# A change to a kernel

A Trainium2 kernel in raw Bass for eight cores. Each change is traced through the code before it is run; then its result is given, and at the end why.

## The inputs

From the reference program:

~~~python
kernel_name = 'mk_conv_seq_d2_conv_nhwc256_r4_4aea4e'
~~~

The reference program's inputs, by name, type and shape, before any split over the cores:

~~~text
x: float32 [32, 56, 56, 64]
L0_conv_kernel: float32 [3, 3, 64]
L1_conv_afno_w1: float32 [2, 16, 4, 32]
L1_conv_afno_b1: float32 [2, 16, 32]
L1_conv_afno_w2: float32 [2, 16, 32, 4]
L1_conv_afno_b2: float32 [2, 16, 4]
L1_conv_wq: float32 [64, 64]
L1_conv_bq: float32 [64]
L1_conv_wk: float32 [64, 64]
L1_conv_bk: float32 [64]
L1_conv_wv: float32 [64, 64]
L1_conv_bv: float32 [64]
L1_conv_lnk_g: float32 [8, 8]
L1_conv_lnk_b: float32 [8, 8]
L1_conv_lnv_g: float32 [8, 8]
L1_conv_lnv_b: float32 [8, 8]
L1_conv_wo: float32 [64, 64]
L1_conv_bo: float32 [64]
L1_conv_w_up: float32 [512, 64]
L1_conv_b_up: float32 [512]
L1_conv_w_down: float32 [64, 512]
L1_conv_b_down: float32 [64]
L1_conv_n1_g: float32 [64]
L1_conv_n1_b: float32 [64]
L1_conv_n2_g: float32 [64]
L1_conv_n2_b: float32 [64]
L1_conv_n3_g: float32 [64]
L1_conv_n3_b: float32 [64]
~~~

## The kernel

This version passes the check below. Parts that the changes do not touch are left out, as marked.

~~~python
from contextlib import ExitStack
import numpy as np
# ... lines 3 to 9 stand in the diff
B, H, W, C = 32, 56, 56, 64
CORES = 8
BC = B // CORES
PAIRS = BC // 2
TOK = H * W
KW = W // 2 + 1
FREQ = KW * H
NB, EXP, HEADS = 16, 8, 8
BS, DH = C // NB, C // HEADS
HID = BS * EXP
RELU_DVE = [(1, 3, 5, 7)] * 8
FF = C * EXP
EPS, LAM = 1e-5, 0.01
P = 128
BANK = 512
T2 = 2 * W
NT = H // 2
CH = 8 * W
NCH = TOK // CH
QUARTERS = [(0, 7), (7, 7), (14, 7), (21, 8)]
KW_JOBS = [j for k, n in QUARTERS for j in ((k, 4), (k + 4, n - 4))]
assert sum(n for _, n in QUARTERS) == KW
STEPS = [(n, b) for n in range(len(QUARTERS)) for b in range(2)]
HC = 2 * NB * HID // P
ROW_TILES = P // 32
CHUNK_OF = [2 * (j % ROW_TILES) + j // ROW_TILES for j in range(HC)]
ST_BANKS = [(len(STEPS) * HC + g) % 6 for g in range(6)] + [6, 7]
UC = FF // P
KV_JOBS = NT // 2
KV_AHEAD, KV_LAG = 6, 6
# ... lines 40 to 51 stand in the diff
VALUES_DVE = tuple(range(0, KV_JOBS, 3)) + (KV_JOBS - 1,)
NEXT_TAPS = (1, 2, 2, 2, 1, 0, 0)
ZW = KW * 2
DW = 2 * ZW
KP = (KW + 1) // 2
HS = 64
TAPS = [(dy, dx) for dy in range(3) for dx in range(3) if (dy, dx) != (1, 1)]
def constants():
    def angle(a, b, n):
        return 2 * np.pi * ((np.outer(a, b)) % n) / n
    k_w, k_h, pos = np.arange(KW), np.arange(H), np.arange(W)
# ... lines 63 to 82 left out
    sign = np.tile([[1.0], [-1.0]], (C, 1))
    same_image = np.kron(np.eye(2), np.ones((C, C)))
    centre = np.eye(P) - same_image / C
    same_head = np.kron(np.eye(P // DH), np.ones((DH, DH)))
    def sum_to_first(n):
        rest, first = np.eye(n), np.zeros((n, n))
        rest[0, 1:], rest[0, 0], first[:, 0] = -1, 0, 1
        return rest, first
    head_rest, head_first = (np.kron(np.eye(P // DH), m) for m in sum_to_first(DH))
    image_rest, image_first = (np.kron(np.eye(2), m) for m in sum_to_first(C))
# ... lines 93 to 99 left out
def laid_out(w):
    f = np.float32
    out = {}
    def pair_col(v):
        return np.tile(np.asarray(v).reshape(C), 2).reshape(P, 1)
    def pair_diag(m):
        z = np.zeros((P, P), f)
        z[:C, :C] = m
        z[C:, C:] = m
# ... lines 109 to 113 left out
    l1 = np.zeros((C, 2, 2, 2, 2, HID), f)
    l2 = np.zeros((2, 2, HID, HC, 2, 16), f)
    for n in range(NB):
        c, blk = n // 2, n % 2
        rows = slice(n * BS, (n + 1) * BS)
        cols = slice(n * BS - (c // 2) * 16, (n + 1) * BS - (c // 2) * 16)
# ... lines 120 to 135 left out
    for n in ("lnk_g", "lnk_b"):
        out["r_" + n] = np.broadcast_to(np.tile(np.asarray(w["L1_conv_" + n]).reshape(C), 2), (P, P))
    w_up, w_down = np.asarray(w["L1_conv_w_up"]), np.asarray(w["L1_conv_w_down"])
    out["w_up"] = np.tile(w_up.T, (2, 1))
    out["b_up"] = np.asarray(w["L1_conv_b_up"]).reshape(UC, P).T
    out["w_down"] = w_down.T.reshape(UC, P, C).transpose(1, 0, 2).reshape(P, UC * C)
    out["w_n3_b0"] = np.concatenate([np.asarray(w["L1_conv_n3_b"]), np.zeros(C, f)]).reshape(P, 1)
    return {n: np.ascontiguousarray(v, dtype=f) for n, v in out.items()}
GROUPS = {
    "first": ("k_eye", "k_eye32", "w_conv", "w_cols", "k_centre", "k_dft_w"),
# ... lines 146 to 150 left out
def packed(arrays):
    joined, places = {}, {}
    for group, names in GROUPS.items():
        at, parts = 0, []
        for n in names:
            a = arrays[n]
            parts.append(np.concatenate([a, np.zeros((P - a.shape[0], a.shape[1]), a.dtype)]))
            places[n] = (group, at, a.shape)
            at += a.shape[1]
# ... lines 160 to 162 left out
def build(nc, x, out, groups, places):
    ctx = ExitStack()
    with ctx:
        def sb(name, shape, dt=F32):
            return ctx.enter_context(nc.sbuf_tensor(name, shape, dt))
        stored = ctx.enter_context(nc.semaphore("stored"))
        sems = []
        def sem(name):
            s = ctx.enter_context(nc.semaphore(name))
            sems.append(s)
            return s
        big = sb("big", [P, 2 * 2 * UC * CH])
        used = groups["prep"].shape[1]
        group_sb = {"first": sb("first_w", list(groups["first"].shape)), "kept": sb("kept_w", list(groups["kept"].shape)),
                    "prep": big[:, 0:used]}
        wt = {n: group_sb[group][0:shape[0], at:at + shape[1]] for n, (group, at, shape) in places.items()}
        eye = wt["k_eye"]
        v_fix, v_first, wo_c, rest_g, k_sel, v_sel, o_sel = (big[:, used + n * P:used + (n + 1) * P] for n in range(7))
        kv_c = big[:, used + 7 * P:used + 9 * P]
        l1_w = sb("l1_w", [P, 2 * P])
        up_w = sb("up_w", [P, FF])
        col = {n: wt["w_cols"][:, i:i + 1] for i, n in enumerate(
            ["n1_g", "n1_b", "n2_g", "n2_b", "n3_g", "n3_b", "bq", "bk", "bv", "bo", "lnv_g", "lnv_b", "b_down"])}
        kv_w = sb("kv_w", [P, 2 * P])
        wo_v, wq_g, gc = sb("wo_v", [P, P]), sb("wq_g", [P, P]), sb("gc", [P, P])
        cb0, qb = sb("cb0", [P, 1]), sb("qb", [P, 1])
        y_b = sb("y_b", [P, 1])
        kvb_col = sb("kvb_col", [P, 2])
        up_b = sb("up_b", [P, UC])
        shrink_lo, over_b = sb("shrink_lo", [P, 1]), sb("over_b", [P, 1])
        dc_b, dc_s = sb("dc_b", [P, 1]), sb("dc_s", [P, 1])
        xin = sb("xin", [P, TOK])
        x1 = sb("x1", [P, TOK])
        flat = sb("flat", [P, H * ZW])
        zw = flat[:, :].rearrange("p (k h r) -> p k h r", h=H, r=2)
        x3 = flat[:, 0:TOK]
        tk = sb("tk", [P, 2 * KP * P])
        tk_tile = tk[:, :].rearrange("p (t c) -> p t c", c=P)
        tk_part = tk[:, :].rearrange("p (k r c) -> p k r c", k=KP, c=P)
        parts = sb("parts", [P, 4 * FREQ])
        f_sb = parts[:, 0:2 * FREQ]
        f_mov = parts[:, 2 * FREQ:4 * FREQ].rearrange("p (b f) -> p b f", f=FREQ)
        ostage = sb("ostage", [P, TOK])
        diag = ostage[:, 0:(len(TAPS) + 1) * 32]
        u_sb = sb("u_sb", [P, U_SLOTS, CH])
# ... lines 208 to 213 stand in the diff
            "p (n c) -> p n c", c=BANK)
        vhat = sb("vhat", [P, 3, 2, P])
        khat = sb("khat", [P, 3, 2, P + 2])
        sx = sb("sx", [P, 2 * KW * HS])
        spec = sx[:, :].rearrange("p (b k h) -> p b k h", b=2, h=HS)
        vw = sx[:, 0:2 * FREQ].rearrange("p (h k r) -> p h k r", h=H, r=2)
        sq = sb("sq", [P, 2, BANK])
        over = sq
        ln_sum, ln_std, ln_rstd = (sb("ln_" + n, [P, NT * 2]) for n in ("sum", "std", "rstd"))
# ... lines 223 to 229 stand in the diff
        ps = ctx.enter_context(nc.psum_tensor("ps", [P, 8, BANK], F32))
        first_in, mid_in, top_in, low_in, prep_in, kept_in, x1_in = (
            sem(n) for n in ("first_in", "mid_in", "top_in", "low_in", "prep_in", "kept_in", "x1_in"))
        diag_out, conv_mm, conv_act, tap_out, conv_pool = (
            sem(n) for n in ("diag_out", "conv_mm", "conv_act", "tap_out", "conv_pool"))
        eps_set, w_mm, w_act, w_sel, w_sign, w_fold_mm = (
            sem(n) for n in ("eps_set", "w_mm", "w_act", "w_sel", "w_sign", "w_fold_mm"))
        ones_out = sem("ones_out")
        x_in, conv_done = sem("x_in"), sem("conv_done")
        ln1_mm, ln1_out, ln1_sq, ln1_sum, ln1_std, ln1_rstd, x_norm = (
            sem(n) for n in ("ln1_mm", "ln1_out", "ln1_sq", "ln1_sum", "ln1_std", "ln1_rstd", "x_norm"))
        dw_mm, dw_out, dc_in, zw_ready, zt_mm, zt_act, zt_dve, dh_mm, f_act, f_dve = (
            sem(n) for n in ("dw_mm", "dw_out", "dc_in", "zw_ready", "zt_mm", "zt_act", "zt_dve", "dh_mm", "f_act", "f_dve"))
        v_dve, v_pool = sem("v_dve"), sem("v_pool")
        m_in = [sem(f"m_in{n}") for n in range(len(QUARTERS))]
        l1_mm, relu_act, relu_dve, l2_mm, over_out, spec_out = (
            sem(n) for n in ("l1_mm", "relu_act", "relu_dve", "l2_mm", "over_out", "spec_out"))
        st_mm, st_act, st_dve, ih_mm, v_out, vt_mm, vt_act, vt_dve, iw_mm, x2_out = (
            sem(n) for n in ("st_mm", "st_act", "st_dve", "ih_mm", "v_out", "vt_mm", "vt_act", "vt_dve", "iw_mm", "x2_out"))
        ln2_mm, ln2_sq, ln2_sum, ln2_std, ln2_rstd, ln2_out, x3_mm, x3_out = (
            sem(n) for n in ("ln2_mm", "ln2_sq", "ln2_sum", "ln2_std", "ln2_rstd", "ln2_out", "x3_mm", "x3_out"))
        kv_mm, kc_out, kv_sqd, kv_summed, kv_stdd, kv_rstdd, k_hat, kv_acc = (
# ... lines 252 to 259 stand in the diff
        assert len(all_sems) == len(sems)
        def bank(b, n, parts=P):
            return ps[0:parts, b, 0:n]
        def quarter(n):
            k, m = QUARTERS[n]
            return slice(k * H, (k + m) * H)
        def st_pairs(g):
            return range(2 * g, min(2 * g + 2, KP))
        def moved(b, ri, cols):
            return f_mov[ri:P:2, b, cols], f_sb[b * C:(b + 1) * C, ri * FREQ + cols.start:ri * FREQ + cols.stop]
        def frequencies(g):
            first, n = KW_JOBS[g]
            return (f_sb.rearrange("p (r k h) -> p k r h", r=2, h=H)[:, first:first + n],
                    bank(g, n * T2).rearrange("p (k r h) -> p k r h", r=2, h=H))
        def wait_values(eng, t):
            on_dve = sum(job <= t for job in VALUES_DVE)
# ... lines 276 to 279 left out
        def norm_values(eng, t, done):
            src, by = head_tiles(t, 1)
            eng.tensor_tensor(vhat[0:T2, t % 3, :, :].rearrange("p s (h d) -> p s h d", d=DH)[:, :, :, 1:],
                              src[:, :, :, 1:], by.broadcast_to([T2, 2, P // DH, DH - 1]), ALU.mult)\
               .then_inc(done, 1)
# ... lines 285 to 299 left out
        def wait_hid_slot(eng, step, half):
            if step >= 2:
                eng.wait_ge(l2_mm, 2 * (step - 2) + half + 1)
        def wait_relu(eng, job):
            step, c = divmod(job, HC)
# ... lines 305 to 307 left out
            else:
                eng.wait_ge(relu_act, job + 1 - on_dve)
        def wait_u(eng, c):
            if c < U_ACT:
                eng.wait_ge(u_act, c + 1)
            else:
                eng.wait_ge(u_dve, c + 1 - U_ACT)
        def wait_u_slot(eng, c):
            if c >= U_SLOTS:
                eng.wait_ge(up_mm, 2 * UC * (c - U_SLOTS + 1))
                eng.wait_ge(res_out, c - U_SLOTS + 1)
        def wait_shared(eng, even, odd, job):
            if job % 2 == 0:
                eng.wait_ge(even, job // 2 + 1)
            else:
                eng.wait_ge(odd, job // 2 + 1)
# ... lines 324 to 329 left out
        def taps_from(row):
            all_pixels = TAPS.index((0, 1) if row else (2, 1))
            return [all_pixels] + [t for t in range(len(TAPS)) if t != all_pixels]
        def tap_regions(i, row, n):
            (r0, r1, c0, c1), src = tap_area(taps_from(row)[i], row, n)
            to, image = (a[:, :].rearrange("p (h w) -> p h w", w=W)[:, r0:r1, c0:c1] for a in (x1, xin))
            assert i or (r0, r1, c0, c1) == (row, row + n, 0, W)
            return to, to if i else image, src
# ... lines 338 to 343 left out
        def conv_tap(dve, i, row, n):
            to, before, src = tap_regions(i, row, n)
            dve.scalar_tensor_tensor(to, src, tap_weight(i, row), before, ALU.mult, ALU.add).then_inc(conv_done, 1)
        def squares_sum(dve, g, squares, summed):
            dve.tensor_reduce(ln_sum[0:T2, g * 8:(g + 1) * 8], squares.rearrange("p (n c) -> p n c", c=C), AX_X, ALU.add)\
               .then_inc(summed, 1)
        def deviations(act, first, last, done):
            at = slice(first * 8, last * 8)
            act.activation(ln_std[0:T2, at], ln_sum[0:T2, at], ACT.Sqrt, bias=eps[0:T2, :]).then_inc(done, 1)
        def inverses(dve, first, last, done):
            at = slice(first * 8, last * 8)
            dve.reciprocal(ln_rstd[0:T2, at], ln_std[0:T2, at]).then_inc(done, 1)
# ... lines 356 to 369 left out
        def ln1_square(act, g):
# ... lines 371 to 373 left out
            act.activation(sq[0:T2, g % 2, :], bank(NEXT_BANKS[g % 2], BANK, T2), ACT.Square, scale=C ** -0.5)\
                .then_inc(ln1_sq, 1)
        def ln1_squares_sum(dve, g):
            dve.wait_ge(ln1_sq, g + 1)
            dve.tensor_copy(tk[0:T2, g * BANK:(g + 1) * BANK], bank(NEXT_BANKS[g % 2], BANK, T2)).then_inc(ln1_out, 1)
            squares_sum(dve, g, sq[0:T2, g % 2, :], ln1_sum)
        def ln1_norm(dve, g):
            tiles = tk[0:T2, g * BANK:(g + 1) * BANK].rearrange("p (n c) -> p n c", c=C)
            dve.wait_ge(ln1_out, g + 1)
            dve.tensor_tensor(tiles, tiles, ln_rstd[0:T2, g * 8:(g + 1) * 8].unsqueeze(2).broadcast_to([T2, 8, C]),
                              ALU.mult).then_inc(x_norm, 1)
# ... lines 385 to 393 left out
        def row_transform_copy(act, g):
            act.wait_ge(dw_mm, g + 1)
            act.activation(zw[:, :, 8 * g:8 * g + 8, :].rearrange("p k h r -> p h k r"),
                           bank(DW_BANKS[g % 5], 4 * DW).rearrange("p (h k r) -> p h k r", h=8, r=2), ACT.Copy,
                           scale=col["n1_g"]).then_inc(dw_out, 1)
# ... lines 399 to 401 left out
        POOL_ROWS = (48, 8)
# ... lines 403 to 416 left out
        with nc.Block() as block:
            @block.sync
            def _(sp):
                sp.dma_start(group_sb["first"][:, :], groups["first"]).then_inc(first_in, 16)
                for row, n, arrived in X_PARTS:
                    at = slice(row * W, (row + n) * W)
                    sp.dma_start(xin[:, at], x[0, :, at]).then_inc(arrived, 16)
# ... lines 424 to 430 left out
            def _(pool):
                pool.memset(eps[:, :], EPS).then_inc(eps_set, 1)
# ... lines 433 to 439 left out
                for t in range(len(TAPS)):
# ... lines 441 to 443 left out
                    to, before, _ = tap_regions(t, *POOL_ROWS)
                    pool.tensor_tensor(to, before, tap_product(t, *POOL_ROWS, product_place(t)), ALU.add).then_inc(conv_pool, 1)
# ... lines 446 to 451 left out
            def _(pe):
                def conv_taps():
                    for t in range(-1, len(TAPS)):
                        for c in range(4):
# ... lines 456 to 462 left out
                            for r in range(4):
                                lanes = slice(32 * r, 32 * r + 32)
                                to = ps[32 * c:32 * c + 32, r, 0:CH].rearrange("p (h w) -> p h w", w=W)[:, r0:r1, c0:c1]
# ... lines 466 to 495 left out
                def folded_weights():
                    pe.wait_ge(w_sel, 2)
                    pe.wait_ge(dw_out, LN1_BANKS.index(FOLD_BANK) + 1)
# ... lines 499 to 523 left out
            def _(act):
                act.wait_ge(eps_set, 1)
                act.activation(ln_std[:, 0:1], eps[:, :], ACT.Sqrt)
                def conv_copy(r):
                    act.wait_ge(conv_mm, 1)
                    act.activation(conv_place(r), bank(r, CH), ACT.Copy).then_inc(conv_act, 1)
# ... lines 530 to 538 left out
                def spectrum_copy(i):
                    act.wait_ge(dw_mm, i + 1)
                    h = 8 * LN1_ORDER[i]
                    act.activation(zw[:, :, h:h + 8, :].rearrange("p k h r -> p h k r"),
                                   bank(LN1_BANKS[i], 4 * DW).rearrange("p (h k r) -> p h k r", h=8, r=2), ACT.Copy,
                                   scale=col["n1_g"]).then_inc(dw_out, 1)
# ... lines 545 to 588 left out
                for t in range(len(TAPS)):
                    _, _, src = tap_regions(t, *POOL_ROWS)
                    act.activation(tap_product(t, *POOL_ROWS, product_place(t)), src, ACT.Copy,
                                   scale=tap_weight(t, POOL_ROWS[0])).then_inc(tap_out, 1)
# ... lines 593 to 624 left out
            def _(dve):
# ... lines 626 to 639 left out
                dve.tensor_tensor(diag[:, 32:].rearrange("p (t c) -> p t c", c=32),
                                  wt["k_eye32"].unsqueeze(1).broadcast_to([P, len(TAPS), 32]),
                                  wt["w_conv"].unsqueeze(2).broadcast_to([P, len(TAPS), 32]), ALU.mult).then_inc(diag_out, 1)
# ... lines 643 to 665 left out
        for pair in range(PAIRS):
            final = pair == PAIRS - 1
            with nc.Block() as block:
                @block.sync
                def _(sp):
# ... lines 671 to 678 left out
                    for c, n in STORES:
                        at = slice(c * CH, (c + n) * CH)
                        sp.wait_ge(o_out, c + n)
                        sp.dma_start(out[pair, :, at], ostage[:, at]).then_inc(stored, 16)
                @block.tensor
                def _(pe):
# ... lines 685 to 694 left out
                    def layer1(step, sub):
# ... lines 696 to 699 left out
                        for g in range(ROW_TILES):
                            job = step * HC + sub * ROW_TILES + g
                            if job < 6:
                                wait_shared(pe, f_act, f_dve, job)
                            else:
                                wait_relu(pe, job - 6)
# ... lines 706 to 708 left out
                    def layer2(step, half):
# ... lines 710 to 714 left out
                        for last in (2, 3):
                            wait_relu(pe, step * HC + half * ROW_TILES + last)
                        for q in range(ROW_TILES):
                            j = half * ROW_TILES + q
                            c = CHUNK_OF[j]
                            mm = pe.matmul(ps[32 * q:32 * q + 32, 6 + step % 2, 0:cols],
                                           wt["w_l2"][:, c * 32:(c + 1) * 32], f_hid[:, step % 2, j, 0:cols],
                                           start=(half == 0), stop=(half == 1))
                        mm.then_inc(l2_mm, 1)
                    def spectrum_transposes(g):
                        if g < 6:
                            job = len(STEPS) * HC - 6 + g
                            wait_relu(pe, job)
                            last = min(max(2 * k + 1 for k in st_pairs(g)), KW - 1)
                            pe.wait_ge(spec_out, max(i + 1 for i, (n, _) in enumerate(STEPS) if QUARTERS[n][0] <= last))
                        else:
                            pe.wait_ge(spec_out, len(STEPS))
                        for k in st_pairs(g):
                            n = pair_rows(k)
                            for b in range(2):
                                o, at = ((k % 2) * 2 + b) * P, (b * KW + 2 * k) * HS
                                mm = pe.transpose(ps[0:n, ST_BANKS[g], o:o + P], sx[:, at:at + n], eye[:, :])
# ... lines 737 to 750 left out
                    for part in range(4):
                        wait_shared(pe, st_act, st_dve, 2 * part)
                        wait_shared(pe, st_act, st_dve, 2 * part + 1)
                        last = [ks[-1] for _, ks, _ in inverse_banks(part)]
                        for i in range(4):
                            for ri, name in enumerate(("k_idft_re", "k_idft_im")):
                                for odd in range(2):
                                    k = 8 * part + 2 * i + odd
                                    if k < KW:
                                        rows = slice(odd * HS, odd * HS + H)
# ... lines 761 to 763 left out
                                        if ri == 1 and k in last:
                                            mm.then_inc(ih_mm, 1)
                    pe.wait_ge(v_out, 8)
                    for g in range(NT // 4):
# ... lines 768 to 771 left out
                    def kv(t):
                        pe.wait_ge(x3_out, min(t + 1, NCH))
                        if t >= 6:
                            pe.wait_ge(kc_out, t - 5)
                        for s in range(2):
                            at = (2 * t + s) * T2
                            mm = pe.matmul(ps[0:T2, t % 6, s * 2 * P:(s + 1) * 2 * P], x3[:, at:at + T2],
                                           kv_w[:, :], start=True, stop=True)
                        mm.then_inc(kv_mm, 1)
                    def keep_busy(n):
                        for _ in range(n):
                            pe.matmul(bank(7, 2 * P), wt["k_centre"][:, :], wt["w_down"][:, 0:2 * P], start=True, stop=True)
                    def kv_products(t):
                        pe.wait_ge(k_hat, t + 1)
                        wait_values(pe, t)
                        for s in range(2):
                            mm = pe.matmul(bank(6, P + 2), vhat[0:T2, t % 3, s, :], khat[0:T2, t % 3, s, :],
                                           start=(t == 0 and s == 0), stop=(t == KV_JOBS - 1 and s == 1))
                        mm.then_inc(kv_acc, 1)
                    for t in range(NT // 4 + 5):
                        if t < NT // 4:
# ... lines 793 to 797 left out
                        if 2 <= t < NT // 4 + 2:
                            g = t - 2
                            pe.wait_ge(x2_out, g + 1)
                            for s in range(4):
                                at = (4 * g + s) * T2
                                mm = pe.matmul(ps[0:T2, g, s * P:(s + 1) * P], x1[:, at:at + T2],
# ... lines 804 to 815 left out
                    for t in range(KV_AHEAD, KV_JOBS + KV_LAG):
                        if t < KV_JOBS:
                            kv(t)
                        if t >= KV_LAG:
                            kv_products(t - KV_LAG)
                        if t >= KV_JOBS:
                            keep_busy(1)
                    keep_busy(1)
                    pe.wait_ge(kvt_ready, 1)
                    pe.matmul(bank(0, P), kvt[:, :], wo_v[:, :], start=True, stop=True).then_inc(t1_mm, 1)
                    keep_busy(1)
                    pe.wait_ge(t1_out, 1)
# ... lines 828 to 834 stand in the diff
                            mm = pe.transpose(ps[:, XT_BANK, s * T2:(s + 1) * T2], tk_tile[0:T2, 4 * c + s, :],
                                              eye[0:T2, 0:T2])
                        mm.then_inc(ut_mm, 1)
                    pe.wait_ge(mix_ready, 1)
                    for g in range(NT // 4):
                        for s in range(4):
# ... lines 841 to 856 stand in the diff
                                wait_u(pe, c)
                            rows = slice(b * C, (b + 1) * C)
                            pe.matmul(bank(UP_BANKS[job], CH), up_w[rows, u * P:(u + 1) * P], u_sb[rows, c % U_SLOTS, :],
                                      start=True, stop=True).then_inc(up_mm, 1)
                    def down(c, u):
                        pe.wait_ge(gelu_out, 2 * UC * c + 2 * u + 2)
                        if u == 0 and DOWN_BANKS[c] == XT_BANK:
                            wait_u(pe, NCH - 1)
# ... lines 865 to 871 stand in the diff
                            mm = pe.matmul(ps[b * C:(b + 1) * C, DOWN_BANKS[c], 0:CH],
                                           wt["w_down"][:, u * C:(u + 1) * C], m_hid[:, c % 2, 2 * u + b, :],
# ... lines 874 to 880 stand in the diff
                                up(c, (2 * u, 2 * u + 1))
                            if half == 0 and c + 1 < NCH:
                                u_transposes(c + 1)
                            if (c, half) == (LN1_FROM, 0) and not final:
                                pe.wait_ge(ln3_out, NT // 4)
# ... lines 886 to 892 stand in the diff
                        down(NCH - 1, u)
                    if not final:
                        pe.wait_ge(gelu_out, NCH * 2 * UC)
                        pe.wait_ge(o_out, LN1_FROM)
                        for g in range(NT // 4):
                            row_transform(pe, g)
                @block.scalar
                def _(act):
                    for g in range(0, 8, 2):
                        first, n = KW_JOBS[g]
                        act.wait_ge(zt_mm, g + 1)
                        act.activation(tk_tile[0:T2, first:first + n, :],
                                       bank(g, n * P, T2).rearrange("p (k c) -> p k c", c=P), ACT.Copy).then_inc(zt_act, 1)
                    for g in range(0, 8, 2):
# ... lines 907 to 909 left out
                        act.activation(*frequencies(g), ACT.Copy).then_inc(f_act, 1)
                    def hidden(step, half):
                        cols = QUARTERS[STEPS[step][0]][1] * H
                        wait_hid_slot(act, step, half)
                        for c in range(half * ROW_TILES, (half + 1) * ROW_TILES):
                            if c not in RELU_DVE[step]:
                                job = step * HC + c
                                act.wait_ge(l1_mm, job + 1)
                                act.activation(f_hid[:, step % 2, c, 0:cols], bank(job % 6, cols), ACT.Relu,
                                               bias=wt["b_l1"][:, CHUNK_OF[c]:CHUNK_OF[c] + 1]).then_inc(relu_act, 1)
                    def above(step):
# ... lines 921 to 924 left out
                        act.activation(over[:, step % 2, 0:cols], bank(6 + step % 2, cols), ACT.Relu,
                                       bias=over_b[:, :]).then_inc(over_out, 1)
                    def spectrum_copies(g):
                        act.wait_ge(st_mm, g + 1)
                        for k in st_pairs(g):
                            cp = act.activation(*st_copy(k), ACT.Copy)
# ... lines 931 to 940 left out
                    for g in range(0, NT // 4, 2):
                        act.wait_ge(vt_mm, g + 1)
                        act.activation(tk[0:DW, g * BANK:(g + 1) * BANK], bank(g, BANK, DW), ACT.Copy).then_inc(vt_act, 1)
                    def kv_square(t):
# ... lines 945 to 947 left out
                        act.activation(kv_sq[0:T2, t % 4, :], bank(t % 6, BANK, T2), ACT.Square, scale=DH ** -0.5)\
                            .then_inc(kv_sqd, 1)
                    def kv_copy(t):
# ... lines 951 to 953 left out
                        act.activation(kc[0:T2, t % 6, :], bank(t % 6, BANK, T2), ACT.Copy).then_inc(kc_out, 1)
                    def kv_deviation(t):
# ... lines 956 to 958 left out
                        act.activation(kv_std[0:T2, t % 2, :], kv_sum[0:T2, t % 2, :], ACT.Sqrt, bias=eps[0:T2, :])\
                            .then_inc(kv_stdd, 1)
                    for t in range(NT // 4 + 3):
                        if t < NT // 4:
# ... lines 963 to 965 left out
                            act.activation(sq[0:T2, t % 2, :], bank(t, BANK, T2), ACT.Square, scale=C ** -0.5).then_inc(ln2_sq, 1)
                        if 1 <= t <= NT // 4:
                            act.wait_ge(ln2_sum, t)
                            deviations(act, t - 1, t, ln2_std)
                        if t >= 3:
                            g = t - 3
                            act.wait_ge(x3_mm, g + 1)
                            act.activation(x3[:, g * CH:(g + 1) * CH], bank(g, CH), ACT.Copy).then_inc(x3_out, 1)
                        if t >= 6:
                            kv_square(t - 6)
                            kv_copy(t - 6)
                        if t >= 8:
                            kv_deviation(t - 8)
                    for t in range(2, KV_JOBS):
                        if t + 2 < KV_JOBS:
                            kv_square(t + 2)
                        kv_deviation(t)
                        if t + 2 < KV_JOBS:
# ... lines 984 to 1005 stand in the diff
                            job = c * 2 * UC + j
# ... lines 1007 to 1014 stand in the diff
                    if not final:
                        act.wait_ge(ln1_sum, NT // 4)
                        deviations(act, 0, NT // 4, ln1_std)
                        for g in range(NT // 4):
                            row_transform_copy(act, g)
                @block.vector
                def _(dve):
                    for g in range(1, 8, 2):
                        first, n = KW_JOBS[g]
                        dve.wait_ge(zt_mm, g + 1)
                        dve.tensor_copy(tk_tile[0:T2, first:first + n, :],
                                        bank(g, n * P, T2).rearrange("p (k c) -> p k c", c=P)).then_inc(zt_dve, 1)
                    dve.wait_ge(dh_mm, 1)
                    dve.tensor_scalar(ps[:, 0, 0:1], ps[:, 0, 0:1], dc_s[:, :], None, ALU.add).then_inc(dc_in, 1)
# ... lines 1029 to 1032 left out
                    dve.tensor_scalar(zw[:, 0, :, 0], zw[:, 0, :, 0], dc_b[:, :], None, ALU.add).then_inc(zw_ready, 1)
                    def hidden(step, half):
                        cols = QUARTERS[STEPS[step][0]][1] * H
                        wait_hid_slot(dve, step, half)
                        for c in range(half * ROW_TILES, (half + 1) * ROW_TILES):
                            if c in RELU_DVE[step]:
                                job = step * HC + c
                                dve.wait_ge(l1_mm, job + 1)
                                dve.tensor_scalar(f_hid[:, step % 2, c, 0:cols], bank(job % 6, cols),
                                                  wt["b_l1"][:, CHUNK_OF[c]:CHUNK_OF[c] + 1], 0.0, ALU.add, ALU.max)\
                                   .then_inc(relu_dve, 1)
                    def shrink(step):
                        n, b = STEPS[step]
                        first, count = QUARTERS[n]
                        src, above = (a.rearrange("p (k h) -> p k h", h=H) for a in (
                            bank(6 + step % 2, count * H), over[:, step % 2, 0:count * H]))
                        dve.wait_ge(over_out, step + 1)
                        dve.scalar_tensor_tensor(spec[:, b, first:first + count, 0:H], src, shrink_lo[:, :], above,
# ... lines 1051 to 1066 left out
                    for part in range(4):
                        for i, (_, ks, held) in enumerate(inverse_banks(part)):
                            at = slice(ks[0], ks[-1] + 1, 2)
                            rows = vw[:, :, at, :].rearrange("p h k r -> p k h r")
                            dve.wait_ge(ih_mm, 2 * part + i + 1)
                            dve.tensor_tensor(rows, bank(held, len(ks) * T2).rearrange("p (k h r) -> p k h r", h=H, r=2),
                                              zw[:, at, :, :], ALU.add).then_inc(v_out, 1)
                    for g in range(1, NT // 4, 2):
                        dve.wait_ge(vt_mm, g + 1)
                        dve.tensor_copy(tk[0:DW, g * BANK:(g + 1) * BANK], bank(g, BANK, DW)).then_inc(vt_dve, 1)
                    def kv_squares_sum(t):
# ... lines 1078 to 1080 left out
                        dve.tensor_reduce(kv_sum[0:T2, t % 2, :],
                                          kv_sq[0:T2, t % 4, :].rearrange("p (n c) -> p n c", c=DH), AX_X, ALU.add)\
# ... lines 1083 to 1095 left out
                    for t in range(NT // 4 + 3):
                        if t < NT // 4:
                            at = slice(t * CH, (t + 1) * CH)
                            dve.wait_ge(iw_mm, t + 1)
                            dve.tensor_tensor(x1[:, at], bank(t, CH), x1[:, at], ALU.add).then_inc(x2_out, 1)
                        if 2 <= t < NT // 4 + 2:
                            a = t - 2
                            dve.wait_ge(ln2_sq, a + 1)
                            squares_sum(dve, a, sq[0:T2, a % 2, :], ln2_sum)
                        if t >= 3:
                            g = t - 3
                            dve.wait_ge(ln2_std, g + 1)
                            inverses(dve, g, g + 1, ln2_rstd)
                            dve.wait_ge(ln2_rstd, g + 1)
                            dve.tensor_tensor(
                                tk[0:T2, g * BANK:(g + 1) * BANK].rearrange("p (n c) -> p n c", c=C)[:, :, 1:],
                                bank(g, BANK, T2).rearrange("p (n c) -> p n c", c=C)[:, :, 1:],
                                ln_rstd[0:T2, g * 8:(g + 1) * 8].unsqueeze(2).broadcast_to([T2, 8, C - 1]), ALU.mult)\
# ... lines 1114 to 1121 left out
                        if t >= 2 and t - 2 in VALUES_DVE:
                            values(t - 2)
                    dve.wait_ge(kv_acc, KV_JOBS)
                    dve.tensor_tensor(kv_masked[:, :], bank(6, P), gk[:, :], ALU.mult).then_inc(kv_chain, 1)
                    dve.wait_ge(kv_chain, 1)
                    dve.scalar_tensor_tensor(kvt[:, :], bk[:, :], ps[:, 6, P:P + 1], kv_masked[:, :],
                                             ALU.mult, ALU.add).then_inc(kvt_ready, 1)
                    dve.wait_ge(t1_mm, 1)
                    dve.tensor_copy(t1[:, :], bank(0, P)).then_inc(t1_out, 1)
                    dve.wait_ge(mix_mm, 1)
# ... lines 1132 to 1145 stand in the diff
                        dve.wait_ge(ut_mm, c + 1)
                        wait_u_slot(dve, c)
                        dve.tensor_copy(u_sb[:, c % U_SLOTS, :], bank(XT_BANK, CH)).then_inc(u_dve, 1)
                    def output(c):
                        at = slice(c * CH, (c + 1) * CH)
# ... lines 1151 to 1165 stand in the diff
                                if t == 0:
                                    dve.wait_ge(x_in, 16)
                                    dve.wait_ge(ln2_mm, NT // 4)
                                else:
                                    dve.wait_ge(conv_done, t)
                                conv_tap(dve, t, 0, 8 * NEXT_DVE)
                            taps_done += NEXT_TAPS[c]
                        if c >= 1 and (final or c < LN1_FROM):
                            output(c - 1)
                        if not final:
                            for u in range(UC):
                                if c >= LN1_FROM and u == UC - 1:
                                    output(c - 1)
                                if (c - LN1_FROM) * UC + u in range(NT // 4):
                                    ln1_squares_sum(dve, (c - LN1_FROM) * UC + u)
                    if not final:
                        dve.wait_ge(ln1_std, 1)
                        inverses(dve, 0, NT // 4, ln1_rstd)
                        dve.wait_ge(ln1_rstd, 1)
                        for g in range(NT // 4):
                            ln1_norm(dve, g)
                    output(NCH - 1)
                @block.gpsimd
                def _(pool):
                    for t in range(NT // 4):
                        pool.wait_ge(iw_mm, t + 1)
                        pool.memset(tk[0:T2, t * BANK:(t + 1) * BANK].rearrange("p (n c) -> p n c", c=C)[:, :, 0:1], 1.0)\
                            .then_inc(ones_out, 1)
                    for t in range(KV_JOBS):
# ... lines 1195 to 1199 left out
                        pool.tensor_tensor(khat[0:T2, t % 3, :, 0:P].rearrange("p s (h d) -> p s h d", d=DH), src,
                                           by.broadcast_to([T2, 2, P // DH, DH]), ALU.mult).then_inc(k_hat, 1)
                        if t not in VALUES_DVE:
                            norm_values(pool, t, v_pool)
                    def residual(c):
# ... lines 1205 to 1207 left out
                        pool.tensor_scalar(ostage[:, c * CH:(c + 1) * CH], u_sb[:, c % U_SLOTS, :], col["n3_g"], y_b[:, :],
                                           ALU.mult, ALU.add).then_inc(res_out, 1)
                    if final:
                        for c in range(NCH):
                            residual(c)
                    else:
                        rows = (8 * NEXT_DVE, H - 8 * NEXT_DVE)
                        pool.wait_ge(x_in, 16)
                        pool.wait_ge(ln2_mm, NT // 4)
                        for t in range(len(TAPS)):
                            if t >= 3:
                                residual(t - 3)
                            to, before, src = tap_regions(t, *rows)
# ... lines 1221 to 1223 left out
                            pool.tensor_scalar(product, src, tap_weight(t, rows[0]), None, ALU.mult).then_inc(tap_out, 1)
                            pool.wait_ge(tap_out, t + 1)
                            pool.tensor_tensor(to, before, product, ALU.add).then_inc(conv_pool, 1)
                        for c in range(len(TAPS) - 3, NCH):
# ... lines 1228 to 1233 left out
def kernel(**inputs):
# ... lines 1235 to 1237 left out
    images = np.asarray(inputs["x"]).reshape(CORES, PAIRS, 2, TOK, C).transpose(0, 1, 2, 4, 3)
# ... lines 1239 to 1246 left out
    result = np.stack([r.results[core]["out_0_dram"] for core in range(CORES)]).reshape(B, C, TOK)
    return np.ascontiguousarray(result.transpose(0, 2, 1)).reshape(B, H, W, C)
~~~

## The check

Each version is built for the chip and then run in the instruction-level simulator with its race detector on. The run must end, and the outputs must be finite and agree with the reference within bounds. A version can fail by a data race, a semaphore race, a deadlock, NaN or inf, wrong values, a read of memory that it has not written, or a refusal by the build. The simulator fills memory that was never written with NaN and refuses most reads of bytes that still belong to an earlier tile.

## Change 1, to the kernel above

~~~diff
--- before.py
+++ after.py
@@ -3,7 +3,7 @@
 import concourse.bass as bass
 import concourse.mybir as mybir
 F32 = mybir.dt.float32
-F32R = mybir.dt.float32r
+I32 = mybir.dt.int32
 ALU = mybir.AluOpType
 ACT = mybir.ActivationFunctionType
 AX_X = mybir.AxisListType.X
@@ -40,12 +40,13 @@
 LN1_FROM = NCH - 2
 XT_BANK = 0
 DOWN_BANKS = (7, 6, 7, 6, 7, 0, 1)
-UP_FIRST = [7, 2, 1, 3, 4, 2, 1, 3]
-UP_LAST = [2, 3, 4, 7]
-UP_BANKS = UP_FIRST + [1 + (job + 3) % 4 for job in range(len(UP_FIRST), NCH * 2 * UC - len(UP_LAST))] + UP_LAST
+UP_FIRST = [1, 2, 3, 4, 5, 6, 1, 2]
+UP_LAST = [3, 4, 7, 2]
+UP_BANKS = UP_FIRST + [1 + (job + 2) % 4 for job in range(len(UP_FIRST), NCH * 2 * UC - len(UP_LAST))] + UP_LAST
 U_SLOTS = 3
-U_ACT = 2
-LN3_ORDER = (0, 2, 1, 3, 4, 5, 6)
+U_ACT = 1
+LN3_BATCHES = ((0, 2), (2, 7))
+NEWTON_STEPS = 3
 NEXT_BANKS = (5, 6)
 NEXT_DVE = NCH - 2
 STORES = ((0, 3), (3, 2), (5, 1), (6, 1))
@@ -208,6 +209,7 @@
         big = big[:, :].rearrange("p (n u t) -> p n u t", n=2, t=CH)
         f_hid = big
         m_hid = big
+        x4_sq = big[:, 1, :, :].rearrange("p u t -> p (u t)").rearrange("p (g c) -> p g c", c=BANK)
         kc = big[:, 0, 0:7, :].rearrange("p a b -> p (a b)")[:, 0:6 * BANK].rearrange(
             "p (n c) -> p n c", c=BANK)
         kv_sq = big[:, 1, 0:5, :].rearrange("p a b -> p (a b)")[:, 0:4 * BANK].rearrange(
@@ -223,7 +225,8 @@
         kv_sum, kv_std = (sb("kv_" + n, [P, 2, BANK // DH]) for n in ("sum", "std"))
         tap_p = sb("tap_p", [P, (NCH - NEXT_DVE) * CH])
         kv_rstd = sb("kv_rstd", [P, 4, BANK // DH])
-        eps = sb("eps", [P, 1])
+        eps, gelu_ready = sb("eps", [P, 1]), sb("gelu_ready", [P, 1])
+        ln_half, ln_prod = sb("ln_half", [P, NT * 2]), sb("ln_prod", [P, NT * 2])
         kv_masked, kvt = sb("kv_masked", [P, P]), sb("kvt", [P, P])
         t1 = sb("t1", [P, P])
         mix = sb("mix", [P, P])
@@ -252,8 +255,8 @@
             sem(n) for n in ("kv_mm", "kc_out", "kv_sqd", "kv_summed", "kv_stdd", "kv_rstdd", "k_hat", "kv_acc"))
         kvt_ready, kv_chain, t1_mm, t1_out, mix_mm, mix_ready = (
             sem(n) for n in ("kvt_ready", "kv_chain", "t1_mm", "t1_out", "mix_mm", "mix_ready"))
-        x4_mm, ln3_sq, ln3_sum, ln3_std, ln3_rstd, ln3_out = (
-            sem(n) for n in ("x4_mm", "ln3_sq", "ln3_sum", "ln3_std", "ln3_rstd", "ln3_out"))
+        x4_mm, x4_kept, ln3_sq, ln3_sum, ln3_guess, ln3_rstd, ln3_out = (
+            sem(n) for n in ("x4_mm", "x4_kept", "ln3_sq", "ln3_sum", "ln3_guess", "ln3_rstd", "ln3_out"))
         ut_mm, u_act, u_dve, up_mm, gelu_out, down_mm, res_out, o_out = (
             sem(n) for n in ("ut_mm", "u_act", "u_dve", "up_mm", "gelu_out", "down_mm", "res_out", "o_out"))
         all_sems = range(sems[0].num, sems[-1].num + 1)
@@ -828,7 +831,7 @@
                     pe.matmul(bank(1, P), wq_g[:, :], t1[:, :], start=True, stop=True).then_inc(mix_mm, 1)
                     keep_busy(1)
                     def u_transposes(c):
-                        pe.wait_ge(ln3_out, LN3_ORDER.index(c) + 1)
+                        pe.wait_ge(ln3_out, c + 1)
                         if c >= 1:
                             wait_u(pe, c - 1)
                         for s in range(4):
@@ -841,16 +844,14 @@
                             mm = pe.matmul(ps[0:T2, g, s * P:(s + 1) * P], x3[:, (4 * g + s) * T2:(4 * g + s + 1) * T2], mix[:, :],
                                            start=True, stop=True)
                         mm.then_inc(x4_mm, 1)
-                        if g == 4:
-                            u_transposes(0)
-                    keep_busy(3)
+                    u_transposes(0)
                     def up(c, jobs):
                         for j in jobs:
                             job, (u, b) = c * 2 * UC + j, divmod(j, 2)
                             if UP_BANKS[job] in UP_BANKS[:job]:
                                 pe.wait_ge(gelu_out, job - UP_BANKS[:job][::-1].index(UP_BANKS[job]))
-                            elif UP_BANKS[job] < NT // 4:
-                                pe.wait_ge(ln3_out, LN3_ORDER.index(UP_BANKS[job]) + 1)
+                            else:
+                                pe.wait_ge(x4_kept, UP_BANKS[job])
                             if job >= len(UP_BANKS) - len(UP_LAST) and UP_BANKS[job] in DOWN_BANKS:
                                 pe.wait_ge(o_out, 5)
                             if j == 0:
@@ -865,7 +866,8 @@
                         elif u == 0 and c == NCH - 1:
                             pe.wait_ge(gelu_out, len(UP_BANKS) - UP_BANKS[::-1].index(DOWN_BANKS[c]))
                         elif u == 0:
-                            pe.wait_ge(gelu_out, len(UP_FIRST) - UP_FIRST[::-1].index(7))
+                            if DOWN_BANKS[c] in UP_FIRST:
+                                pe.wait_ge(gelu_out, len(UP_FIRST) - UP_FIRST[::-1].index(DOWN_BANKS[c]))
                             if c >= 2:
                                 pe.wait_ge(o_out, c - 1)
                         for b in range(2):
@@ -874,7 +876,16 @@
                                            start=(u == 0), stop=(u == UC - 1))
                         if u == UC - 1:
                             mm.then_inc(down_mm, 1)
-                    for c in range(NCH):
+                    up(0, range(4))
+                    u_transposes(1)
+                    up(0, range(4, 8))
+                    for half in range(2):
+                        for u in (2 * half, 2 * half + 1):
+                            down(0, u)
+                        up(1, range(4 * half, 4 * half + 4))
+                        if half == 0:
+                            u_transposes(2)
+                    for c in range(2, NCH):
                         for half in range(2):
                             us = (2 * half, 2 * half + 1)
                             for u in us:
@@ -886,7 +897,7 @@
                             for u in us:
                                 if (c - LN1_FROM) * UC + u in range(NT // 4) and not final:
                                     ln1_product(pe, (c - LN1_FROM) * UC + u)
-                            if c >= 1:
+                            if c >= 2:
                                 for u in us:
                                     down(c - 1, u)
                     for u in range(UC):
@@ -984,22 +995,23 @@
                             kv_copy(t + 2)
                     def ln3_square(g):
                         act.wait_ge(x4_mm, g + 1)
-                        if g >= 2:
-                            act.wait_ge(ln3_sum, g - 1)
-                        act.activation(sq[0:T2, g % 2, :], bank(g, BANK, T2), ACT.Square, scale=C ** -0.5).then_inc(ln3_sq, 1)
+                        act.activation(x4_sq[0:T2, g, :], bank(g, BANK, T2), ACT.Square, scale=C ** -0.5).then_inc(ln3_sq, 1)
+                    def x4_copy(g):
+                        act.activation(tk[0:T2, g * BANK:(g + 1) * BANK], bank(g, BANK, T2), ACT.Copy).then_inc(x4_kept, 1)
                     def u_copy(c):
                         act.wait_ge(ut_mm, c + 1)
                         wait_u_slot(act, c)
                         act.activation(u_sb[:, c % U_SLOTS, :], bank(XT_BANK, CH), ACT.Copy).then_inc(u_act, 1)
-                    for g in range(NT // 4 + 1):
-                        if g < NT // 4:
-                            ln3_square(g)
+                    act.activation(gelu_ready[:, :], eps[:, :], ACT.Gelu)
+                    for g in range(NT // 4):
+                        ln3_square(g)
+                        if g == NT // 4 - 1:
+                            u_copy(0)
                         if g >= 1:
-                            act.wait_ge(ln3_sum, g)
-                            deviations(act, g - 1, g, ln3_std)
-                        if g == 4:
-                            u_copy(0)
+                            x4_copy(g)
                     for c in range(NCH):
+                        if c == 1:
+                            act.wait_ge(ln3_sum, NT // 4)
                         if c >= 2:
                             act.wait_ge(down_mm, c - 1)
                         for j in range(2 * UC):
@@ -1007,8 +1019,6 @@
                             act.wait_ge(up_mm, job + 1)
                             act.activation(m_hid[:, c % 2, j, :], bank(UP_BANKS[job], CH), ACT.Gelu,
                                            bias=up_b[:, j // 2:j // 2 + 1]).then_inc(gelu_out, 1)
-                            if j == 3 and c + 1 < U_ACT:
-                                u_copy(c + 1)
                             g = (c - LN1_FROM) * UC + (j - 3) // 2
                             if not final and j % 2 == 1 and 0 <= g < NT // 4:
                                 ln1_square(act, g)
@@ -1132,14 +1142,33 @@
                     dve.tensor_tensor(mix[:, :], bank(1, P), gc[:, :], ALU.add).then_inc(mix_ready, 1)
                     def ln3_squares_sum(g):
                         dve.wait_ge(ln3_sq, g + 1)
-                        squares_sum(dve, g, sq[0:T2, g % 2, :], ln3_sum)
+                        squares_sum(dve, g, x4_sq[0:T2, g, :], ln3_sum)
+                    def ln3_inverses(batch):
+                        first, last = LN3_BATCHES[batch]
+                        at = slice(first * 8, last * 8)
+                        half, y, prod = (a[0:T2, at] for a in (ln_half, ln_rstd, ln_prod))
+                        guesses = batch * (2 + 3 * NEWTON_STEPS - 1)
+                        dve.wait_ge(ln3_sum, last)
+                        dve.tensor_scalar(half, ln_sum[0:T2, at], EPS, -0.5, ALU.add, ALU.mult).then_inc(ln3_guess, 1)
+                        dve.wait_ge(ln3_guess, guesses + 1)
+                        dve.tensor_scalar(y.bitcast(I32), half.bitcast(I32), -0.5, float(0x5f3759df - 0x40400000),
+                                          ALU.mult, ALU.add).then_inc(ln3_guess, 1)
+                        for step in range(NEWTON_STEPS):
+                            done = guesses + 2 + 3 * step
+                            dve.wait_ge(ln3_guess, done)
+                            dve.tensor_tensor(prod, half, y, ALU.mult).then_inc(ln3_guess, 1)
+                            dve.wait_ge(ln3_guess, done + 1)
+                            dve.tensor_tensor(prod, prod, y, ALU.mult).then_inc(ln3_guess, 1)
+                            dve.wait_ge(ln3_guess, done + 2)
+                            dve.scalar_tensor_tensor(y, prod, 1.5, y, ALU.add, ALU.mult)\
+                               .then_inc(ln3_guess if step < NEWTON_STEPS - 1 else ln3_rstd, 1)
                     def ln3_norm(g):
-                        dve.wait_ge(ln3_std, g + 1)
-                        inverses(dve, g, g + 1, ln3_rstd)
-                        dve.wait_ge(ln3_rstd, LN3_ORDER.index(g) + 1)
+                        to = tk[0:T2, g * BANK:(g + 1) * BANK].rearrange("p (n c) -> p n c", c=C)
+                        dve.wait_ge(ln3_rstd, 1 if g < LN3_BATCHES[0][1] else 2)
+                        if g >= 1:
+                            dve.wait_ge(x4_kept, g)
                         dve.tensor_tensor(
-                            tk[0:T2, g * BANK:(g + 1) * BANK].rearrange("p (n c) -> p n c", c=C),
-                            bank(g, BANK, T2).rearrange("p (n c) -> p n c", c=C),
+                            to, to if g >= 1 else bank(g, BANK, T2).rearrange("p (n c) -> p n c", c=C),
                             ln_rstd[0:T2, g * 8:(g + 1) * 8].unsqueeze(2).broadcast_to([T2, 8, C]), ALU.mult)\
                            .then_inc(ln3_out, 1)
                     def u_copy(c):
@@ -1151,15 +1180,20 @@
                         dve.wait_ge(down_mm, c + 1)
                         dve.wait_ge(res_out, c + 1)
                         dve.tensor_tensor(ostage[:, at], bank(DOWN_BANKS[c], CH), ostage[:, at], ALU.add).then_inc(o_out, 1)
-                    for g in range(NT // 4):
+                    for g in range(*LN3_BATCHES[0]):
                         ln3_squares_sum(g)
-                        if g == 1:
-                            ln3_norm(0)
-                    for g in LN3_ORDER[1:]:
+                    ln3_inverses(0)
+                    for g in range(*LN3_BATCHES[0]):
+                        ln3_norm(g)
+                    for g in range(*LN3_BATCHES[1]):
+                        ln3_squares_sum(g)
+                    u_copy(1)
+                    ln3_inverses(1)
+                    for g in range(*LN3_BATCHES[1]):
                         ln3_norm(g)
                     taps_done = 0
                     for c in range(NCH):
-                        if U_ACT <= c + 1 < NCH:
+                        if U_ACT < c + 1 < NCH:
                             u_copy(c + 1)
                         if not final:
                             for t in range(taps_done, taps_done + NEXT_TAPS[c]):
~~~

### Trace

1. The hunks in order.
- Imports: `F32R` becomes `I32`.
- Constants: `UP_FIRST`, `UP_LAST`, the middle of `UP_BANKS`, and `U_ACT` 2 to 1. `LN3_ORDER` goes; `LN3_BATCHES` and `NEWTON_STEPS` arrive.
- Buffers: `x4_sq` is a view over `big[:, 1]`; `gelu_ready`, `ln_half` and `ln_prod` are new.
- Semaphores: `ln3_std` is replaced by `x4_kept` and `ln3_guess`.
- PE: `u_transposes` waits, its position after the x4 products, the waits in `up` and `down`, and a hand-ordered start for c = 0 and 1.
- ACT: squares into `x4_sq`, copies of x4 into `tk`, an early Gelu, and a wait on `ln3_sum` at c = 1.
- DVE: Newton inverse roots, normalisation from `tk`, and placement of `u_copy(1)`.

2. Constants. H = W = 56, so NT = 28 and NT//4 = 7. TOK = 3136 and CH = 448, so NCH = 7. FF = 512, so UC = 4 and 2*UC = 8, which gives 56 jobs. `UP_FIRST` covers jobs 0 to 7 with banks 1,2,3,4,5,6,1,2. The middle covers jobs 8 to 51: job 8 gets 1+10%4 = 3, job 9 gets 4, job 10 gets 1, job 11 gets 2, job 51 gets 1+53%4 = 2. `UP_LAST` gives job 52 bank 3, job 53 bank 4, job 54 bank 7 and job 55 bank 2.

3. `x4_sq`: 8 * 448 = 3584 columns, regrouped as 7 * 512. The shape is exact. It overlays `m_hid[:, 1]`, which ACT first writes at c = 1. ACT then holds `act.wait_ge(ln3_sum, NT // 4)`, and DVE makes 7 such increments, so every read of `x4_sq` is finished. The earlier tenant `kv_sq` was read by DVE before `mix_ready`, which precedes every `x4_mm`. Closed.

4. Newton arithmetic. `half` = -(v+eps)/2. Its bits as int32 are -2^31 + hb, and times -0.5 that is 2^30 - hb/2. Adding 0x5f3759df - 0x40400000 gives 0x5f3759df - (hb + 0x800000)/2, which is the usual guess for v+eps. The immediate exceeds 2^24, so fp32 rounds it, which only nudges the guess by a few low bits. `prod` = half*y*y, then (prod + 1.5)*y, is the correct step. Source and output have the same width in SBUF.

5. `ln3_guess` counts. Batch 0 increments 1 + 1 + 3 + 3 + 2 = 10, and `guesses` for batch 1 is 2 + 9 - 1 = 10. The waits inside batch 0 are 1, then 2,3,4, then 5,6,7, then 8,9,10. Each follows its producer, as the Trainium skill (VectorE: DVE Perf Modes) demands for a same-engine read-after-write. Closed.

6. Start of the pipeline. PE writes x4 into banks 0 to 6. ACT runs square 0, square 1, copy 1, and so on to square 6, then `u_copy(0)`, then copy 6. `u_copy(0)` needs `ut_mm` 1, which needs `ln3_out` 1. DVE supplies it from sums 0 and 1, inverses 0, norm 0. Nothing there depends on copy 6, so there is no cycle. Norm 1 waits `x4_kept` 1, from copy 1.

7. Is bank 0 safe for `u_transposes(0)`? The square of group 0 precedes `ln3_sum` and `ln3_rstd`, and norm 0 is the last reader before `ln3_out` 1. Safe.

8. First PE jobs. Jobs 0 to 3 use banks 1 to 4 and wait `x4_kept` 1 to 4. Copy b is the b-th increment, so each wait names the last reader of bank b. `u_transposes(1)` needs `ln3_out` 2 and `u_act` 1; both come. Jobs 4 and 5 wait `x4_kept` 5 and 6. Job 6 on bank 1 waits `gelu_out` 1; job 7 waits 2.

9. `wait_u(1)` with U_ACT = 1 is `u_dve` 1, given by DVE's explicit `u_copy(1)`. The loop then copies 2 to 6, for 6 increments in all, matching `wait_u(6)` = 6. `down(0)` uses bank 7, untouched by `UP_FIRST`. `down(1)` uses bank 6 and waits `gelu_out` 8 - 2 = 6, which is job 5's Gelu. Job 8 on bank 3 waits `gelu_out` 3. These close.

10. Middle trip: job 30 has bank 1 + 32%4 = 1. Its last earlier use is job 26, so it waits `gelu_out` 27. Good.

11. Last trip: c = 6, u = 3 calls `up(6, (6, 7))`, so job = 54 and `UP_BANKS[54]` = 7. Is 7 in `UP_BANKS[:54]`? Jobs 0 to 7 use 1 to 6, jobs 8 to 51 use 1 to 4, and jobs 52 and 53 use 3 and 4. Bank 7 is absent. The first test therefore fails and the new `else:` runs `pe.wait_ge(x4_kept, UP_BANKS[job])`, that is `x4_kept >= 7`.

12. Who increments `x4_kept`? The name is new, so all its uses stand in the diff. Only `x4_copy` increments it, by 1, under `if g >= 1` in `for g in range(NT // 4)`: g = 1 to 6, giving 6. The value 7 cannot be reached in pair 0. The removed guard `elif UP_BANKS[job] < NT // 4` would have skipped bank 7, and the old `UP_FIRST` also contained 7.

13. Consequence: PE stops before job 54. ACT then waits `up_mm` 55 for that Gelu, `down(6, 3)` never runs, DVE's `output(6)` waits `down_mm` 7, and the last store waits on `o_out`. No other path raises `x4_kept`.

14. Anything earlier? Job 52 on bank 3 waits `gelu_out` 49, and 53 on bank 4 waits 50; neither is a down bank. In-place norms in `tk` follow `x4_kept` g, so ACT's write precedes DVE's access. `u_transposes(c)` follows `ln3_out` c+1, and norms run in order 0 to 6. `ln_half` and `ln_prod` are written before being read. No earlier race or refusal appears in the printed lines.

15. Weighing: the riskier-looking overlays and the integer guess hold. The wait for `x4_kept` 7 against a maximum of 6 is met on every schedule, in the first pair. The forecast is a deadlock at up job 54.

Verdict before the run: it deadlocks (chance of passing: 3 in 100).

### Result

The version deadlocked.

~~~text
DeadlockException: Deadlock detected!
simulate(): machine quiescent with 9 timeline(s) still parked — deadlock:
  Core 0: ACT waits for PE, PE waits for ACT.
  Core 0: ACT is stuck at I-2070 (Activation, kernel.py:1020): up_mm (Sem193) is 54 and must be >= 55. PE I-1558 (Matmult, kernel.py:860) would add 1, but comes 1 instruction after I-1557, where PE is stuck; 57 more instructions would add to it.
  Core 0: PE is stuck at I-1557 (EventSemaphore, just before kernel.py:860): x4_kept (Sem184) is 6 and must be >= 7. ACT I-4028 (Activation, kernel.py:1000) would add 1, but comes 200 instructions after I-2070, where ACT is stuck; 5 more instructions would add to it.
  Core 0: PL is stuck at I-2727 (EventSemaphore, just after kernel.py:1242): barrier_Pool_Activation_PE_DVE_SP_gather (Sem96) is 0 and must be >= 4. ACT I-2718 (Drain, just after kernel.py:399) would add 1, but comes 14 instructions after I-2070, where ACT is stuck; 19 more instructions would add to it.
  Core 0: DVE is stuck at I-2564 (TensorCopy, kernel.py:381): ln1_sq (Sem124) is 6 and must be >= 7. ACT I-2075 (Activation, kernel.py:377) would add 1, but comes 3 instructions after I-2070, where ACT is stuck.
  Core 0: SP is stuck at I-589 (DMACopy, kernel.py:685): o_out (Sem197) is 5 and must be >= 6. DVE I-2568 (TensorTensor, kernel.py:1182) would add
~~~

## Trying a fix

Steps 11 and 12 found this fault: PE's parked wait for x4_kept >= 7 is job 54's on bank 7, while the value 6 is all that six copies give. ACT's up_mm >= 55 waits for that same job. The bank-range guard has to return.

~~~diff
--- before.py
+++ after.py
@@ -851,5 +851,5 @@
                             if UP_BANKS[job] in UP_BANKS[:job]:
                                 pe.wait_ge(gelu_out, job - UP_BANKS[:job][::-1].index(UP_BANKS[job]))
-                            else:
+                            elif UP_BANKS[job] < NT // 4:
                                 pe.wait_ge(x4_kept, UP_BANKS[job])
                             if job >= len(UP_BANKS) - len(UP_LAST) and UP_BANKS[job] in DOWN_BANKS:
~~~

Banks 1 to 6 keep their x4_kept waits, and bank 7, which holds no x4 group, gets none. Job 54 still waits for o_out 5, the read of down(4) from bank 7. That count comes from output(4), before DVE's parked place. The risk is a fault in the unseen tail or the final pair, such as bank reuse by the next row transform or the Newton values. Job 55 waits for gelu_out 52, which is reachable. Chance of passing: 87 in 100.

The patched version passed the check.

The run confirms the guard: job 54 no longer waits for a copy that bank 7 never gets, and neither the unseen tail nor the final pair fails the check. The patched version was not run on a chip. The patch cures the fault and gives up no overlap and no part of the change. Dropping 7 from `UP_LAST` would be another place, but would alter the bank schedule.

## Why change 1 failed

The rule that decides the case comes from the code: a wait may not ask for more than its semaphore can ever reach. Before the change, the first use of bank 7 was job 0, where the range test skipped the wait; the later job on it found 7 in `UP_BANKS[:job]` and waited for `gelu_out`. A chip would hang as well (not run); the debugging page of the Trainium skill names unsatisfiable semaphore waits as a cause of hangs.

The trace in hindsight. The forecast was right, by the right cause, and steps 11 and 12 decided it. Step 13 is wrong about where DVE and SP stop. PE parks before `down(5, 2)`, so `down_mm` stays at 5 and `output(5)` cannot run either. DVE never reaches `output(6)`: it parks in `ln1_squares_sum(6)`, waiting for `ln1_sq` 7, which ACT would give after its Gelu of job 55. `o_out` therefore stays at 5, and SP parks at the third store, which needs 6, not at the last, which needs 7.

The first result settles that the order of steps 6 to 10 lets core 0 reach job 54, but it does not test the final pair. The pass of the patched version does. Step 3's claim about the earlier tenant `kv_sq` leaned on partly left-out lines, and step 4's rounding claim was worked from the code; that pass supports both in the simulator only.

To carry over. When a bank schedule changes and a range test becomes a bare `else:`, find each bank's first use, including those in the tail list, and compare the count it waits for with the total its semaphore can reach.
